# A change to a kernel

A Trainium2 kernel in raw Bass. Each change is traced through the code before it is run; then its result is given, and at the end why.

## The inputs

From the reference program:

~~~python
kernel_name = 'mk_decoder_preln_d1_seqx_r2_da12f2'
~~~

The reference program's inputs, by name, type and shape:

~~~text
x: float32 [8, 224, 512]
ctx_768: float32 [8, 750, 384]
L0_attn_w_qkv: float32 [2048, 512]
L0_attn_w_gated: float32 [1024, 512]
L0_attn_w_proj: float32 [512, 1024]
L0_attn_decay: float32 [8]
L0_xattn_Wq: float32 [512, 512]
L0_xattn_Wk: float32 [384, 512]
L0_xattn_Wv: float32 [384, 512]
L0_xattn_Wo: float32 [512, 512]
L0_xattn_bo: float32 [512]
L0_ffn_w1: float32 [2048, 512]
L0_ffn_b1: float32 [2048]
L0_ffn_w2: float32 [512, 2048]
L0_ffn_b2: float32 [512]
L0_ffn_gamma: float32 [512]
L0_ffn_beta: float32 [512]
~~~

## The kernel

This version passes the check below. Parts that the changes do not touch are left out, as marked.

~~~python
from contextlib import ExitStack
import numpy as np
import concourse.bass as bass
from concourse import mybir
F32 = mybir.dt.float32
F32R = mybir.dt.float32r
BF16 = mybir.dt.bfloat16
ALU = mybir.AluOpType
ACT = mybir.ActivationFunctionType
AX = mybir.AxisListType
NB, T, D = 8, 224, 512
TT = 112
H = 8
DK, DV = 64, 128
SC, DC = 750, 384
ST = 125
NST = SC // ST
KC = D // 128
CC = DC // 128
# ... lines 20 to 37 left out
def build(nc, x, ctx_t, wa, wp, wb, w1, w2, decay, bo, b1, b2, gamma, beta, ident, xpos, bits, out):
    g_scr = nc.dram_tensor("g_scr", (NB, 128, H, T), F32, kind="Internal").ap()
    pw_scr = nc.dram_tensor("pw_scr", (H, T + TT), F32, kind="Internal").ap()
    x1_scr = nc.dram_tensor("x1_scr", (NB, T, D), F32, kind="Internal").ap()
    x2_scr = nc.dram_tensor("x2_scr", (NB, T, D), F32, kind="Internal").ap()
    x2_flat = x2_scr.rearrange("b t d -> (b t) d").rearrange("(n p) d -> n p d", p=128)
    out_flat = out.rearrange("b t d -> (b t) d").rearrange("(n p) d -> n p d", p=128)
    stack = ExitStack()
    with stack:
        def alloc(into, name, shape, dt):
            return into.enter_context(nc.sbuf_tensor(name, shape, dt))
# ... lines 49 to 60 left out
        xb = alloc(pa, "xb", [TT, 2, D], F32)
# ... lines 62 to 77 left out
        gn_ve = small[:, 160:176].rearrange("p (g t h) -> p g t h", g=2, t=2)
        gn_rs = small[:, 176:192].rearrange("p (g t h) -> p g t h", g=2, t=2)
        gn_nm = small[:, 192:208].rearrange("p (g t h) -> p g t h", g=2, t=2)
        w_scan = alloc(pa, "w_scan", [128, 1024], F32)
        qk_raw = alloc(pa, "qk_raw", [128, 2, 2 * T], F32)
        qk_sin = alloc(pa, "qk_sin", [128, 2, 2 * T], F32)
        qk_cos = alloc(pa, "qk_cos", [128, 2, 2 * T], F32)
        land = ExitStack()
        wa_raw = alloc(land, "wa_raw", [128, 2, KC, 512], F32)
        land.close()
        gate = alloc(pa, "gate", [128, H, T], F32)
        s_f = alloc(pa, "s_f", [TT, 2, T + TT], F32)
        s_hi = alloc(pa, "s_hi", [TT, 2, T + TT], F32R)
        s_lo = alloc(pa, "s_lo", [TT, 2, T + TT], F32R)
        alloc(pa, "land_rest", [128, 2 * KC * 512 - H * T - 3 * 2 * (T + TT)], F32)
        g_f = alloc(pa, "g_f", [128, H, T], F32)
        pa.close()
        nrm_rows = nrm[:, :, :, :].rearrange("p t h n -> p (t h n)")
        pw_bit = nrm_rows[0:1, 0:NBIT * H].rearrange("p (b h) -> p b h", b=NBIT)
        pw_dec = nrm_rows[0:1, 64:64 + NBIT * H].rearrange("p (b h) -> p b h", b=NBIT)
        pw_exp = nrm_rows[0:1, 128:128 + NBIT * H].rearrange("p (b h) -> p b h", b=NBIT)
        pw_zero = nrm_rows[0:1, 1024:1024 + H * TT].rearrange("p (h n) -> p h n", h=H)
        pw_row = g_f[0:1, :, :]
        pw_rev = dmat[0:1, :, :]
        d_rev = nrm_rows[:, 0:H * T].rearrange("p (h t) -> p h t", h=H)
        pw = ExitStack()
        wb_hi = alloc(pw, "wb_hi", [128, 14, 512], F32R)
        wb_lo = alloc(pw, "wb_lo", [128, 14, 512], F32R)
        w1_q = alloc(pw, "w1_q", [128, KC, HID], BF16)
        w2_q = alloc(pw, "w2_q", [128, HC, D], BF16)
        wq_inv = alloc(pw, "wq_inv", [128, 2], F32)
        w_mean = alloc(pw, "w_mean", [128, 2], F32)
        pa2 = ExitStack()
        w_raw = alloc(pa2, "w_raw", [128, 2, 2048], F32)
        wp_hi = alloc(pa2, "wp_hi", [128, H, 512], F32R)
        wp_lo = alloc(pa2, "wp_lo", [128, H, 512], F32R)
        g_in = alloc(pa2, "g_in", [128, 2, H, T], F32)
        g_hi = alloc(pa2, "g_hi", [128, 2, H, T], F32R)
        g_lo = alloc(pa2, "g_lo", [128, 2, H, T], F32R)
        xr = alloc(pa2, "xr", [TT, 2, D], F32)
        xo = alloc(pa2, "xo", [TT, 2, D], F32)
        w_t1 = alloc(pa2, "w_t1", [128, 2048], F32)
# ... lines 120 to 125 stand in the diff
        xn2 = alloc(pb, "xn2", [TT, 2, D], F32)
        yt_hi = alloc(pb, "yt_hi", [128, KC, T], F32R)
        yt_lo = alloc(pb, "yt_lo", [128, KC, T], F32R)
        q_hi = alloc(pb, "q_hi", [128, KC, T], F32R)
        q_lo = alloc(pb, "q_lo", [128, KC, T], F32R)
        k_hi = alloc(pb, "k_hi", [128, KC, SC], F32R)
        k_lo = alloc(pb, "k_lo", [128, KC, SC], F32R)
        v_cat = alloc(pb, "v_cat", [ST, NST, 4, 4, DK], F32R)
        ctx_raw = alloc(pb, "ctx_raw", [128, CC, SC], F32)
        o_f = alloc(pb, "o_f", [128, KC, T], F32)
# ... lines 136 to 142 stand in the diff
        bl_rs = small2[:, 18:20]
        negmax = small2[:, 32:48].rearrange("p (t h) -> p t h", t=2)
        rsum = small2[:, 48:64].rearrange("p (t h) -> p t h", t=2)
        rinv = small2[:, 64:80].rearrange("p (t h) -> p t h", t=2)
        pc = ExitStack()
        c_hi = alloc(pc, "c_hi", [128, CC, SC], F32R)
        c_lo = alloc(pc, "c_lo", [128, CC, SC], F32R)
        pc.close()
        prob = alloc(pb, "prob", [TT, 2, 2, SC], F32)
        pt_hi = alloc(pb, "pt_hi", [ST, 3, 2 * T], F32R)
# ... lines 153 to 163 stand in the diff
        xq_t = alloc(ph, "xq_t", [128, 2, KC, 128], BF16)
        h_f = alloc(ph, "h_f", [128, 2, HID], F32)
        h_g = alloc(ph, "h_g", [128, 2, HID], F32)
        hq = alloc(ph, "hq", [128, 2, HID], BF16)
        hq_t = alloc(ph, "hq_t", [128, 2, HC, 128], BF16)
        cout = alloc(ph, "cout", [128, 2, D], F32)
# ... lines 170 to 175 stand in the diff
        const_in = sem("const_in")
        wa_in = [sem("wa_in0"), sem("wa_in1")]
        wa_split_hi = sem("wa_split_hi")
        wa_split_lo = sem("wa_split_lo")
        d_pow = sem("d_pow")
        d_step = sem("d_step")
        d_scr = sem("d_scr")
        d_in = sem("d_in")
        d_mat = sem("d_mat")
        held_dve = sem("held_dve")
        held_pool = sem("held_pool")
        init = sem("init")
        x_in = sem("x_in")
        ln_stats = sem("ln_stats")
        ln_var = sem("ln_var")
        ln_eps = sem("ln_eps")
        ln_rstd = sem("ln_rstd")
        xn_done = sem("xn_done")
        xt_full = sem("xt_full")
        xt_hi_done = sem("xt_hi_done")
        xt_lo_done = sem("xt_lo_done")
        qk_full = sem("qk_full")
        qk_raw_done = sem("qk_raw_done")
        qk_shuf = sem("qk_shuf")
        qk_sin_done = sem("qk_sin_done")
        qk_cos_done = sem("qk_cos_done")
        qk_rot = sem("qk_rot")
        qk_hi_done = sem("qk_hi_done")
        qk_lo_done = sem("qk_lo_done")
        v_full = sem("v_full")
        v_hi_done = sem("v_hi_done")
        v_lo_done = sem("v_lo_done")
        s_full = sem("s_full")
        s_mul = sem("s_mul")
        s_hi_done = sem("s_hi_done")
        s_lo_done = sem("s_lo_done")
        pv_done = sem("pv_done")
        gn_stats = sem("gn_stats")
        gn_var = sem("gn_var")
        gn_eps = sem("gn_eps")
        gn_rstd = sem("gn_rstd")
# ... lines 217 to 232 left out
        wf_q = sem("wf_q")
# ... lines 234 to 240 left out
        x1_out = sem("x1_out")
        bo_in = sem("bo_in")
        b_x_in = sem("b_x_in")
# ... lines 244 to 255 left out
        c_in = sem("c_in")
        c_hi_done = sem("c_hi_done")
        c_lo_done = sem("c_lo_done")
# ... lines 259 to 281 left out
        x2_done = sem("x2_done")
        x2_out = sem("x2_out")
        f_const = sem("f_const")
        f_bias = sem("f_bias")
        f_init = sem("f_init")
        f_in = [sem("f_in0"), sem("f_in1")]
        f_vec = sem("f_vec")
        f_var = sem("f_var")
        f_eps = sem("f_eps")
        f_rstd = sem("f_rstd")
# ... lines 292 to 406 left out
        def a_act():
            act = nc.scalar
            def w_hi_part(n):
                act.wait_ge(wa_in[n % 2], 16 * (n // 2 + 1))
                act.activation(wa_hi[:, :, n, :], wa_raw[:, n % 2, :, :], ACT.Copy).then_inc(wa_split_hi, 1)
# ... lines 412 to 428 left out
                for t in range(2):
                    for h in range(4):
                        bank, cols = head_bank(t, 4 * g + h)
                        m = act.activation(nrm[:, t, 4 * g + h, :], P[:TT, bank, cols], ACT.Identity,
                                           bias=gn_nm[:, g, t, h:h + 1], scale=gn_rs[:, g, t, h:h + 1])
                m.then_inc(nrm_done, 1)
            def w_abs(b, k):
                act.wait_ge(scan_in, 32 * b + 16 * k + 16)
                act.activation(w_scan[:, :], w_scan[:, :], ACT.Abs, accum_out=w_part[:, k:k + 1]).then_inc(scan_abs, 1)
            def body(b, more):
                for u in range(4):
                    if u == 3:
                        w_abs(b, 0)
                    act.wait_ge(v_full, 4 * b + u + 1)
                    act.activation(v_hi[:, u // 2, (u % 2) * 512:(u % 2 + 1) * 512], P[:TT, RING[u], :], ACT.Copy).then_inc(v_hi_done, 1)
                for u in range(4):
                    if u == 3:
                        w_abs(b, 1)
                    act.wait_ge(gate_full, 4 * b + u + 1)
                    act.activation(gate[:, 2 * u:2 * u + 2, :].rearrange("p c t -> p (c t)"), P[:, RING[u], 0:2 * T], ACT.Silu).then_inc(gate_done, 1)
                for h in range(H):
                    act.wait_ge(s_mul, 8 * b + h + 1)
                    if h >= 2:
                        act.wait_ge(pv_done, 8 * b + h - 1)
                    act.activation(s_hi[:, h % 2, :], s_f[:, h % 2, :], ACT.Copy).then_inc(s_hi_done, 1)
                if more:
                    x_hi(b + 1)
                    qk_copy(b + 1, 0)
                normalise(b, 0)
                if more:
                    qk_copy(b + 1, 1)
                    qk_split(b + 1, 0)
                    qk_copy(b + 1, 2)
                normalise(b, 1)
                if more:
                    qk_copy(b + 1, 3)
                    qk_split(b + 1, 1)
                    qk_split(b + 1, 2)
                    qk_split(b + 1, 3)
            act.sem_inc(nrm_done, A_LN0)
            w_hi_part(0)
# ... lines 470 to 485 stand in the diff
            body(NB - 1, False)
        def a_dve():
            dve = nc.vector
            dve.sem_inc(g_done, G0)
            def ln_stats_part(b):
                dve.wait_ge(x_in, 16 * b + 16)
                for t in range(2):
                    dve.bn_stats(ln_st[:, t, :], xb[:, t, :]).then_inc(ln_stats, 1)
                for t in range(2):
                    dve.wait_ge(ln_stats, 2 * b + t + 1)
                    dve.sem_inc(held_dve, 1)
                    dve.bn_aggr(ln_mv[:, t, :], ln_st[:, t, :]).then_inc(ln_var, 1)
            def ln_scale_part(b):
                dve.wait_ge(ln_rstd, b + 1)
                for t in range(2):
                    dve.tensor_scalar(xb[:, t, :], xb[:, t, :], ln_mv[:, t, 0:1], ln_rs[:, t:t + 1], ALU.subtract, ALU.mult).then_inc(xn_done, 1)
            def w_lo_part(n):
                dve.wait_ge(wa_split_hi, n + 1)
                dve.tensor_tensor(wa_lo[:, :, n, :], wa_raw[:, n % 2, :, :], raw(wa_hi[:, :, n, :]), ALU.subtract).then_inc(wa_split_lo, 1)
            def x_lo(b):
                for t in range(2):
                    dve.wait_ge(xt_hi_done, 2 * b + t + 1)
                    tile = slice(t * TT, (t + 1) * TT)
                    dve.tensor_tensor(xt_lo[:, :, tile], P[:, 4 + t, 0:KC * TT].rearrange("p (c t) -> p c t", c=KC),
                                      raw(xt_hi[:, :, tile]), ALU.subtract).then_inc(xt_lo_done, 1)
            def rot_step(b, u):
                if u >= 2:
                    w = u - 2
                    dve.wait_ge(qk_hi_done, 4 * b + w + 1)
                    out_ = qk_lo[:, w // 2, 2 * (w % 2):2 * (w % 2) + 2, :].rearrange("p c t -> p (c t)")
                    hi_ = qk_hi[:, w // 2, 2 * (w % 2):2 * (w % 2) + 2, :].rearrange("p c t -> p (c t)")
                    dve.tensor_tensor(out_, qk_sin[:, w % 2, :], raw(hi_), ALU.subtract).then_inc(qk_lo_done, 1)
                if u < 4:
                    dve.wait_ge(qk_raw_done, 4 * b + u + 1)
                    if u >= 2:
                        dve.wait_ge(qk_lo_done, 4 * b + u - 1)
                    dve.sem_inc(held_dve, 1)
                    dve.stream_shuffle(qk_sin[:, u % 2, :], qk_raw[:, u % 2, :], SWAP).then_inc(qk_shuf, 1)
                    dve.wait_ge(qk_shuf, 4 * b + u + 1)
                    table = tab[:, 2 * (u // 2) + 1, 2 * (u % 2):2 * (u % 2) + 2, :].rearrange("p c t -> p (c t)")
                    dve.tensor_tensor(qk_sin[:, u % 2, :], qk_sin[:, u % 2, :], table, ALU.mult).then_inc(qk_sin_done, 1)
                if 1 <= u < 5:
                    w = u - 1
                    dve.wait_ge(qk_sin_done, 4 * b + w + 1)
                    dve.wait_ge(qk_cos_done, 4 * b + w + 1)
                    dve.tensor_tensor(qk_sin[:, w % 2, :], qk_sin[:, w % 2, :], qk_cos[:, w % 2, :], ALU.add).then_inc(qk_rot, 1)
# ... lines 532 to 545 left out
            def body(b, more):
# ... lines 547 to 549 left out
                    dve.tensor_tensor(v_lo[:, u // 2, half], P[:TT, RING[u], :], raw(v_hi[:, u // 2, half]), ALU.subtract).then_inc(v_lo_done, 1)
                if more:
                    ln_stats_part(b + 1)
                    ln_scale_part(b + 1)
                for h in range(H + 1):
                    if h < H:
                        dve.wait_ge(s_full, 8 * b + h + 1)
                        if h >= 2:
                            dve.wait_ge(s_lo_done, 8 * b + h - 1)
                        dve.tensor_tensor(s_f[:, h % 2, 0:T], P[:TT, RING[h % 4], 0:T], dmat[:, h, :], ALU.mult)
                        dve.tensor_tensor(s_f[:, h % 2, T:T + TT], P[:TT, RING[h % 4], T:T + TT], dmat[:, h, 0:TT], ALU.mult).then_inc(s_mul, 1)
                    if h >= 1:
                        w = h - 1
                        dve.wait_ge(s_hi_done, 8 * b + w + 1)
                        dve.tensor_tensor(s_lo[:, w % 2, :], s_f[:, w % 2, :], raw(s_hi[:, w % 2, :]), ALU.subtract).then_inc(s_lo_done, 1)
                head_stats(b, 0, 0)
                if more:
                    x_lo(b + 1)
                head_stats(b, 0, 1)
                head_mean(b, 0)
                head_stats(b, 1, 0)
                head_stats(b, 1, 1)
                head_mean(b, 1)
                head_shift(b, 0)
                if more:
                    rot_step(b + 1, 0)
                head_shift(b, 1)
                if more:
                    rot_step(b + 1, 1)
                    rot_step(b + 1, 2)
                dve.wait_ge(g_out, 16 * b + 16)
                for u in range(4):
                    dve.wait_ge(t_full, 4 * b + u + 1)
                    dve.wait_ge(gate_done, 4 * b + u + 1)
                    dve.tensor_tensor(g_f[:, 2 * u:2 * u + 2, :].rearrange("p c t -> p (c t)"), P[:, RING[u], 0:2 * T],
                                      gate[:, 2 * u:2 * u + 2, :].rearrange("p c t -> p (c t)"), ALU.mult).then_inc(g_done, 1)
                if more:
                    for u in range(3, 6):
                        rot_step(b + 1, u)
            ln_stats_part(0)
            ln_scale_part(0)
            w_lo_part(0)
# ... lines 592 to 603 stand in the diff
                have = 2 ** k
                more = min(have, T - have)
                dve.wait_ge(d_step, k + 1)
                dve.tensor_tensor(pw_row[:, :, have:have + more], pw_row[:, :, 0:more],
# ... lines 608 to 615 stand in the diff
            with dve.Fori(0, NB - 1) as b:
                body(b, True)
            body(NB - 1, False)
        def a_pe():
            pe = nc.tensor
            def x_transposes(b):
                for t in range(2):
                    pe.wait_ge(xn_done, 2 * b + t + 1)
                    if not isinstance(b, int):
                        pe.wait_ge(s_mul, 8 * b - 1 + t)
                    for c in range(KC):
                        m = pe.transpose(P[:, 4 + t, c * TT:(c + 1) * TT], xb[:, t, c * 128:(c + 1) * 128], idn[:TT, :TT])
                    m.then_inc(xt_full, 1)
            def qk_products(b):
                pe.wait_ge(xt_lo_done, 2 * b + 2)
                for u in range(4):
                    if isinstance(b, int):
                        pe.wait_ge(wa_split_lo, u // 2 + 1)
                    for j in range(2):
                        n = 4 * (u // 2) + 2 * (u % 2) + j
                        for c in range(KC):
                            cols = slice((n % 4) * 128, (n % 4 + 1) * 128)
                            m = mm3(pe, P[:, RING[u], j * T:(j + 1) * T], wa_hi[:, c, n // 4, cols], wa_lo[:, c, n // 4, cols],
                                    xt_hi[:, c, :], xt_lo[:, c, :], c == 0, c == KC - 1)
                    m.then_inc(qk_full, 1)
            def body(b, more):
                for u in range(4):
                    pe.wait_ge(qk_raw_done, 4 * b + u + 1)
                    pe.wait_ge(g_done, G0 + 4 * b - 3 + u)
                    pe.wait_ge(wa_split_lo, 3 + u % 2)
                    t, n = u // 2, 2 + u % 2
                    tile = slice(t * TT, (t + 1) * TT)
                    for c in range(KC):
                        m = mm3(pe, P[:TT, RING[u], :], xt_hi[:, c, tile], xt_lo[:, c, tile], wa_hi[:, c, n, :], wa_lo[:, c, n, :],
                                c == 0, c == KC - 1)
                    m.then_inc(v_full, 1)
                for u in range(4):
                    pe.wait_ge(v_lo_done, 4 * b + u + 1)
                    pe.wait_ge(wa_split_lo, 5 + u // 2)
                    for j in range(2):
                        n = 2 * u + j
                        cols = slice((n % 4) * 128, (n % 4 + 1) * 128)
# ... lines 658 to 700 left out
                            m = pe.transpose(P[:, RING[u], j * T + t * TT:j * T + (t + 1) * TT], nrm[:, t, 2 * u + j, :], idn[:TT, :TT])
                    m.then_inc(t_full, 1)
            pe.wait_ge(ident_in, 16)
            x_transposes(0)
            qk_products(0)
            with pe.Fori(0, NB - 1) as b:
                body(b, True)
            body(NB - 1, False)
        WP_LOADS, WB_LOADS = 2, 4
        W_CUTS = [(0, 4), (4, 7), (7, 10), (10, 14)]
        F_PIECES = [(k, c) for k in range(2) for c in range(4)]
        W_USES = WP_LOADS + WB_LOADS + len(F_PIECES)
        def w_source(n):
            if n < WP_LOADS:
                return wp[n * 512:(n + 1) * 512, :].rearrange("(c p) n -> p c n", p=128), 4, 512
            if n < WP_LOADS + WB_LOADS:
                a, b = W_CUTS[n - WP_LOADS]
                return wb[a * 128:b * 128, :].rearrange("(c p) n -> p c n", p=128), b - a, 512
            k, c = F_PIECES[n - WP_LOADS - WB_LOADS]
            if k == 0:
                return w1[c * 128:(c + 1) * 128, :].rearrange("(c p) n -> p c n", p=128), 1, HID
            return w2[c * 512:(c + 1) * 512, :].rearrange("(c p) n -> p c n", p=128), 4, 512
        def w_place(n):
            _, chunks, width = w_source(n)
            return w_raw[:, n % 2, 0:chunks * width].rearrange("p (c n) -> p c n", c=chunks)
        def w_target(hi, n):
            if n < WP_LOADS:
                return (wp_hi if hi else wp_lo)[:, 4 * n:4 * n + 4, :]
            a, b = W_CUTS[n - WP_LOADS]
            return (wb_hi if hi else wb_lo)[:, a:b, :]
        N_SPLIT = WP_LOADS + WB_LOADS
        W_SPLIT_AT = ((2, 3), (4, 5), (), (), (), (), (), ())
        F_QUANT_AT = ((), (), (0,), (1,), (2,), (3, 4), (5, 6), (7,))
        X10 = 4
        def a2_sync():
            sp = nc.sync
            sp.wait_ge(t_full, 4 * NB)
            sp.wait_ge(g_out, 16 * NB + 16)
            sp.dma_start(xr[:, :, :], x[0].rearrange("(t p) d -> p t d", p=TT)).then_inc(xr_in, 16)
            def pair(j, last):
                for k in range(2):
# ... lines 742 to 747 stand in the diff
                        sp.dma_start(xr[:, :, :], x[2 * j + k + 1].rearrange("(t p) d -> p t d", p=TT)).then_inc(xr_in, 16)
# ... lines 749 to 754 stand in the diff
            pool.wait_ge(g_out, 16 * NB + 16)
            pool.memset(ones[:, :], 1.0).then_inc(ones_done, 1)
            for n in range(WP_LOADS, W_USES):
                pool.wait_ge(w_used[n % 2], n // 2)
                pool.dma_start(w_place(n), w_source(n)[0]).then_inc(w_in[n % 2], 16)
        def w_arrived(eng, n):
            if n < WP_LOADS:
                eng.wait_ge(wp_in[n], 16)
            else:
                eng.wait_ge(w_in[n % 2], 16 * (n // 2))
        def a2_act():
            act = nc.scalar
            def w_hi_part(n):
                w_arrived(act, n)
                act.activation(w_target(True, n), w_place(n), ACT.Copy).then_inc(w_hi_done, 1)
            act.wait_ge(pv_done, 8 * NB)
            for n in range(WP_LOADS):
                w_hi_part(n)
            act.wait_ge(t_full, 4 * NB)
            for b in range(NB):
                act.wait_ge(g_back[b % 2], 16 * (b // 2 + 1))
                if b >= 2:
                    act.wait_ge(y_full, 2 * b - 2)
                act.activation(g_hi[:, b % 2, :, :], g_in[:, b % 2, :, :], ACT.Copy).then_inc(gs_hi, 1)
                for n in W_SPLIT_AT[b]:
                    w_hi_part(n)
        def a2_dve():
            dve = nc.vector
            dve.sem_inc(x1_done, X10)
            def w_lo_part(n):
                dve.wait_ge(w_hi_done, n + 1)
                dve.tensor_tensor(w_target(False, n), w_place(n), raw(w_target(True, n)), ALU.subtract).then_inc(w_used[n % 2], 1)
            def f_quant(m):
                n = N_SPLIT + m
                k, c = F_PIECES[m]
                w_arrived(dve, n)
                if m >= 1:
                    dve.wait_ge(wf_q, 3 * m)
                dve.tensor_scalar(w_t1[:, :], w_raw[:, n % 2, :], wq_inv[:, k:k + 1], -1.0, ALU.mult, ALU.max).then_inc(wf_q, 1)
                dve.wait_ge(wf_q, 3 * m + 1)
                dve.sem_inc(w_used[n % 2], 1)
                dve.tensor_scalar(w_t1[:, :], w_t1[:, :], 1.0, MAGIC, ALU.min, ALU.add).then_inc(wf_q, 1)
                dve.wait_ge(wf_q, 3 * m + 2)
                dst = w1_q[:, c, :] if k == 0 else w2_q[:, 4 * c:4 * c + 4, :].rearrange("p c n -> p (c n)")
                dve.tensor_scalar(dst, w_t1[:, :], MAGIC, None, ALU.subtract).then_inc(wf_q, 1)
            def f_scale():
                dve.wait_ge(wf_tot, 1)
                dve.tensor_scalar(w_mean[:, :], P[:, 4, 0:2], 1.0 / (D * HID), EPS, ALU.mult, ALU.max).then_inc(wf_scale, 1)
# ... lines 803 to 805 left out
            for n in range(WP_LOADS):
                w_lo_part(n)
            for b in range(NB):
# ... lines 809 to 812 left out
                for n in W_SPLIT_AT[b]:
                    w_lo_part(n)
                if b == 0:
                    f_scale()
                for m in F_QUANT_AT[b]:
                    f_quant(m)
            residual_a2(NB - 1)
        def residual_a2(b):
            dve = nc.vector
            dve.wait_ge(xr_in, 16 * b + 16)
            if b >= 1:
                dve.wait_ge(x1_out, 16 * b)
            for t in range(2):
                dve.wait_ge(y_full, 2 * b + t + 1)
                dve.tensor_tensor(xo[:, t, :], P[:TT, 2 * (b % 2) + t, :], xr[:, t, :], ALU.add).then_inc(x1_done, 1)
        def a2_pe():
            pe = nc.tensor
            pe.wait_ge(scan_sum, 2 * NB + 1)
            pe.wait_ge(ones_done, 1)
            pe.wait_ge(g_done, G0 + 4 * NB)
            pe.matmul(P[:, 4, 0:2], ones[:, :], w_acc[:, :], start=True, stop=True).then_inc(wf_tot, 1)
            pe.wait_ge(w_used[0], 1)
            pe.wait_ge(w_used[1], 1)
            def pair(j):
                for k in range(2):
                    pe.wait_ge(gs_lo, 2 * j + k + 1)
                    for t in range(2):
                        pe.wait_ge(x1_done, 4 * j + 2 * k + t + 1)
                        tile = slice(t * TT, (t + 1) * TT)
                        for c in range(H):
                            m = mm3(pe, P[:TT, 2 * k + t, :], g_hi[:, k, c, tile], g_lo[:, k, c, tile], wp_hi[:, c, :], wp_lo[:, c, :],
                                    c == 0, c == H - 1)
                        m.then_inc(y_full, 1)
            with pe.Fori(0, NB // 2 - 1) as j:
                pair(j)
            pair(NB // 2 - 1)
        X20 = 2
        NT = 3 * H
        K_WIDE = (376, 374)
        K_HALF = (slice(0, 376), slice(376, SC))
        KV_BANK = (6, 7, 4, 5)
        on_hi, on_lo = k_hi[:, :, 0:T], k_lo[:, :, 0:T]
        def score_row(t):
            return P[:TT, 2 * t:2 * t + 2, :].rearrange("p b n -> p (b n)")[:, 0:SC]
# ... lines 857 to 873 stand in the diff
            sp.wait_ge(x2_done, X20 + 2 * b + 2)
            sp.dma_start(x2_scr[b].rearrange("(t p) d -> p t d", p=TT), xs[:, :, :]).then_inc(x2_out, 16)
        def b_pool():
            pool = nc.gpsimd
            pool.sem_inc(x2_out, 16)
            def ln(b):
                pool.wait_ge(b_var, 2 * b + 2)
                pool.sem_inc(held_pool, 1)
                pool.tensor_scalar(bl_ve, bl_mv[:, :, 1], EPS, None, ALU.add).then_inc(b_eps, 1)
                pool.wait_ge(b_eps, b + 1)
                pool.tensor_tensor(bl_rs, bl_ve, mhalf[:TT, 0:2], ALU.pow).then_inc(b_rstd, 1)
            def residual(b):
                pool.wait_ge(x2_out, 16 * b + 16)
                for t in range(2):
                    pool.wait_ge(b_xn, 2 * b + t + 1)
                    pool.tensor_tensor(xs[:, t, :], xc[:, t, :], bo_b[:, :], ALU.add).then_inc(b_xbias, 1)
            ln(0)
            with pool.Fori(0, NB - 1) as b:
                residual(b)
                ln(b + 1)
            residual(NB - 1)
        def b_act():
            act = nc.scalar
            def x_hi(b):
                for t in range(2):
                    act.wait_ge(b_xt_full, 2 * b + t + 1)
                    act.activation(yt_hi[:, :, t * TT:(t + 1) * TT],
                                   P[:, 2 + t, 0:KC * TT].rearrange("p (c t) -> p c t", c=KC), ACT.Copy).then_inc(b_xt_hi, 1)
            def q_hi_part(b):
                for u in range(2):
                    act.wait_ge(b_q_full, 2 * b + u + 1)
                    act.activation(q_hi[:, 2 * u:2 * u + 2, :].rearrange("p c t -> p (c t)"), P[:, 4 + u, 0:2 * T], ACT.Copy,
                                   scale=QK_SCALE).then_inc(b_q_hi, 1)
            def c_hi_part(b, c):
                act.activation(c_hi[:, c, :], ctx_raw[:, c, :], ACT.Copy).then_inc(c_hi_done, 1)
            def body(b, prefetch):
                for u in range(8):
                    act.wait_ge(k_full, 8 * b + u + 1)
                    act.activation(k_hi[:, u // 2, K_HALF[u % 2]], P[:, KV_BANK[u % 4], 0:K_WIDE[u % 2]], ACT.Copy).then_inc(k_hi_done, 1)
                for s in range(NST):
                    act.wait_ge(bv_full, NST * b + s + 1)
                    act.activation(v_cat[:, s, :, 0:4:3, :], P[:ST, KV_BANK[s % 4], :].rearrange("p (c j d) -> p c j d", c=4, j=2),
# ... lines 916 to 927 left out
                def o_half(h):
                    act.wait_ge(o_full, NT * b + 3 * h + 3)
                    here, there = slice((h % 2) * DK, (h % 2 + 1) * DK), slice((1 - h % 2) * DK, (2 - h % 2) * DK)
                    act.activation(o_tmp[here, :], P[there, 7, (h % 2) * T:(h % 2 + 1) * T], ACT.Copy).then_inc(o_tmp_done, 1)
# ... lines 932 to 948 left out
                if prefetch:
                    x_hi(b + 1)
                    act.wait_ge(c_in, 16 * b + 32)
# ... lines 952 to 961 left out
            act.wait_ge(c_in, 16)
# ... lines 963 to 968 left out
        def b_dve():
            dve = nc.vector
            def ln_stats_part(b):
                dve.wait_ge(b_x_in, 16 * b + 16)
                for t in range(2):
                    dve.bn_stats(bl_st[:, t, :], xc[:, t, :]).then_inc(b_stats, 1)
# ... lines 975 to 978 left out
            def ln_scale_part(b):
                dve.wait_ge(b_rstd, b + 1)
                for t in range(2):
                    dve.tensor_scalar(xn2[:, t, :], xc[:, t, :], bl_mv[:, t, 0:1], bl_rs[:, t:t + 1], ALU.subtract, ALU.mult).then_inc(b_xn, 1)
# ... lines 983 to 993 left out
            def c_lo_part(b, c):
                dve.wait_ge(c_hi_done, CC * b + c + 1)
                dve.tensor_tensor(c_lo[:, c, :], ctx_raw[:, c, :], raw(c_hi[:, c, :]), ALU.subtract).then_inc(c_lo_done, 1)
            def body(b, prefetch):
# ... lines 998 to 1033 left out
                dve.tensor_copy(r_x[:, :, :, :].rearrange("p t h d -> p (t h) d"),
                                small2[:, 64:80].rearrange("p (n d) -> p n d", d=1).broadcast_to([TT, 2 * H, DK])).then_inc(r_exp, 1)
# ... lines 1036 to 1056 left out
            dve.wait_ge(bo_in, 16)
# ... lines 1058 to 1066 left out
        def b_pe():
# ... lines 1068 to 1084 left out
            def body(b, prefetch):
                for u in range(8):
# ... lines 1087 to 1091 left out
                    for c in range(CC):
                        if u == 0:
                            pe.wait_ge(c_lo_done, CC * b + c + 1)
# ... lines 1095 to 1136 left out
                            q, o = slice((s % 2) * T, (s % 2 + 1) * T), slice((h % 2) * T, (h % 2 + 1) * T)
                            pe.matmul(P[:, 7, o], v, pt_hi[:, g, q], start=s == 0, stop=False)
                            m = pe.matmul(P[:, 7, o], v, pt_lo[:, g, q], start=False, stop=s == NST - 1)
                        m.then_inc(o_full, 1)
                scores(0, 0)
                scores(0, 1)
                for h in range(1, H):
                    scores(h, 0)
                    if h >= 2:
                        outputs(h - 2)
                    transposes(h - 1)
                    scores(h, 1)
                outputs(H - 2)
                transposes(H - 1)
                pe.wait_ge(r_exp, b + 1)
                for t in range(2):
                    for c in range(KC):
                        m = pe.transpose(P[:, t, c * TT:(c + 1) * TT], r_x[:, t, 2 * c:2 * c + 2, :].rearrange("p h d -> p (h d)"),
                                         idn[:TT, :TT])
                    m.then_inc(r_full, 1)
                if prefetch:
                    x_transposes(b + 1)
                outputs(H - 1)
                if prefetch:
                    q_products(b + 1)
                pe.wait_ge(on_lo_done, b + 1)
                for t in range(2):
                    tile = slice(t * TT, (t + 1) * TT)
                    for c in range(KC):
                        m = mm3(pe, P[:TT, t, :], on_hi[:, c, tile], on_lo[:, c, tile], wb_hi[:, WO + c, :], wb_lo[:, WO + c, :],
                                c == 0, c == KC - 1)
                    m.then_inc(z_full, 1)
            pe.wait_ge(x1_done, X10 + 2 * NB)
            x_transposes(0)
            q_products(0)
            with pe.Fori(0, NB - 1) as b:
                body(b, True)
            body(NB - 1, False)
        NV = 13
        NH = 9
        def c_sync():
            sp = nc.sync
# ... lines 1179 to 1188 stand in the diff
                sp.dma_start(cx[:, k, :], x2_flat[t]).then_inc(f_in[k], 16)
            def store(j, k):
                t = 2 * j + k
                sp.wait_ge(f_y, t + 1)
                sp.dma_start(out_flat[t], cout[:, k, :]).then_inc(f_out[k], 16)
            load(1, 0)
            load(1, 1)
            with sp.Fori(0, FT // 2 - 2) as j:
                for k in range(2):
                    store(j, k)
                    load(j + 2, k)
            for j in (FT // 2 - 2, FT // 2 - 1):
                for k in range(2):
                    store(j, k)
            for k in range(2):
# ... lines 1204 to 1210 stand in the diff
            pool.memset(magic[:, :], MAGIC).then_inc(f_init, 1)
            pool.tensor_copy(idb[:, :], idn[:, :]).then_inc(f_init, 1)
            pool.wait_ge(f_const, 32)
            def scale(j, k):
                t = 2 * j + k
                for n in range(2):
                    pool.wait_ge(f_var, 2 * t + n + 1)
                    pool.sem_inc(held_pool, 1)
                    pool.tensor_scalar(cs[:, k, 16 + n:17 + n], cs[:, k, 13 + 2 * n:14 + 2 * n], EPS, None, ALU.add).then_inc(f_eps, 1)
                    pool.wait_ge(f_eps, 2 * t + n + 1)
                    pool.tensor_tensor(cs[:, k, 18 + n:19 + n], cs[:, k, 16 + n:17 + n], mhalf[:, 0:1], ALU.pow).then_inc(f_rstd, 1)
            def affine(j, k):
                t = 2 * j + k
                pool.wait_ge(f_vec, NV * t + 6)
                pool.tensor_tensor(cn[:, k, :], cn[:, k, :], gam_b[:, :], ALU.mult).then_inc(f_gam, 1)
                pool.wait_ge(f_gam, 2 * t + 1)
                pool.tensor_tensor(cn[:, k, :], cn[:, k, :], bet_b[:, :], ALU.add).then_inc(f_gam, 1)
            def residual(j, k):
                pool.wait_ge(f_out[k], 16 * j + 16)
                pool.tensor_tensor(cout[:, k, :], cx[:, k, :], b2_b[:, :], ALU.add).then_inc(f_res, 1)
            def step(j, k):
                scale(j + 1, k)
                residual(j + k, 1 - k)
                affine(j + 1, k)
            scale(0, 0)
            affine(0, 0)
            pool.wait_ge(f_bias, 32)
            residual(0, 0)
            scale(0, 1)
            affine(0, 1)
            with pool.Fori(0, FT // 2 - 1) as j:
                step(j, 0)
                step(j, 1)
            residual(FT // 2 - 1, 1)
        def c_act():
            act = nc.scalar
            act.wait_ge(f_init, 2)
            def x_out(j, k):
                t = 2 * j + k
                act.wait_ge(f_xt_full, t + 1)
                act.activation(xq_t[:, k, :, :].rearrange("p c n -> p (c n)"), bank_bf(6)[:, 0:512], ACT.Copy).then_inc(f_xt, 1)
# ... lines 1252 to 1280 left out
        def c_dve():
            dve = nc.vector
            def normal(j, k, part):
                t = 2 * j + k
                v, base = cs[:, k, :], NV * t
                if part == 0:
                    dve.wait_ge(f_in[k], 16 * j + 16)
                    dve.bn_stats(v[:, 0:6], cx[:, k, :]).then_inc(f_vec, 1)
# ... lines 1289 to 1293 left out
                elif part == 1:
                    dve.wait_ge(f_rstd, 2 * t + 1)
                    dve.tensor_scalar(cn[:, k, :], cx[:, k, :], v[:, 12:13], v[:, 18:19], ALU.subtract, ALU.mult).then_inc(f_vec, 1)
# ... lines 1297 to 1320 left out
            def piece(j, k, q):
# ... lines 1322 to 1324 left out
                dve.scalar_tensor_tensor(h_f[:, k, cols], P[:, q, :], cs[:, k, 24:25], b1_b[:, cols], ALU.mult, ALU.add).then_inc(f_h, 1)
# ... lines 1326 to 1365 left out
            dve.wait_ge(f_bias, 32)
# ... lines 1367 to 1450 left out
def xpos_tables():
    f = np.float32
    scale_vec = (np.arange(0, D, 2, dtype=f) + f(0.4 * D)) / f(1.4 * D)
    pos = np.arange(T, dtype=f)
    scale = scale_vec.astype(np.float64)[None, :] ** (pos[:, None] / f(512.0)).astype(np.float64)
    half = D // 2
    inv_freq = (1.0 / 10000.0 ** (np.arange(half, dtype=np.float64) / half)).astype(f)
    angle = (pos[:, None] * inv_freq[None, :]).astype(np.float64)
    sign = np.where(np.arange(D) % 2 == 0, -1.0, 1.0)
# ... lines 1460 to 1465 left out
def kernel(x, ctx_768, L0_attn_w_qkv, L0_attn_w_gated, L0_attn_w_proj, L0_attn_decay, L0_xattn_Wq, L0_xattn_Wk,
# ... lines 1467 to 1471 left out
    arrays = {
        "x": x, "ctx_t": np.asarray(ctx_768).transpose(0, 2, 1),
        "wa": wa.reshape(D, 6, 512), "wp": np.asarray(L0_attn_w_proj).T,
        "wb": np.concatenate([L0_xattn_Wq, L0_xattn_Wk, L0_xattn_Wv, L0_xattn_Wo], axis=0),
        "w1": np.asarray(L0_ffn_w1).T, "w2": np.asarray(L0_ffn_w2).T,
        "decay": L0_attn_decay, "bo": L0_xattn_bo, "b1": L0_ffn_b1, "b2": L0_ffn_b2,
        "gamma": L0_ffn_gamma, "beta": L0_ffn_beta,
# ... lines 1479 to 1482 left out
    for name, a in arrays.items():
        a = np.ascontiguousarray(a)
        data[f"in_{name}"] = a
        args.append(nc.dram_tensor(f"in_{name}", a.shape, mybir.dt.from_np(a.dtype), kind="ExternalInput").ap())
    out = nc.dram_tensor("out", (NB, T, D), F32, kind="ExternalOutput").ap()
    build(nc, *args, out)
    return run_bass_kernel_spmd(nc, [data], core_ids=[0]).results[0]["out"]
~~~

## The check

Each version is built for the chip and then run in the instruction-level simulator with its race detector on. The run must end, and the outputs must be finite and agree with the reference within bounds. A version can fail by a data race, a semaphore race, a deadlock, NaN or inf, wrong values, a read of memory that it has not written, or a refusal by the build. The simulator fills memory that was never written with NaN and refuses most reads of bytes that still belong to an earlier tile.

## Change 1, to the kernel above

~~~diff
--- before.py
+++ after.py
@@ -120,6 +120,7 @@
         ones = alloc(pa2, "ones", [128, 128], F32)
         pa2.close()
         pb = ExitStack()
+        small2 = alloc(pb, "small2", [TT, 128], F32)
         bo_b = alloc(pb, "bo_b", [TT, D], F32)
         xc = alloc(pb, "xc", [TT, 2, D], F32)
         xs = alloc(pb, "xs", [TT, 2, D], F32)
@@ -136,7 +137,6 @@
         o_tmp = alloc(pb, "o_tmp", [128, T], F32)
         r_b = alloc(pb, "r_b", [128, KC, T], F32)
         r_x = alloc(pb, "r_x", [TT, 2, H, DK], F32)
-        small2 = alloc(pb, "small2", [TT, 128], F32)
         bl_st = small2[:, 0:12].rearrange("p (t n) -> p t n", t=2)
         bl_mv = small2[:, 12:16].rearrange("p (t n) -> p t n", t=2)
         bl_ve = small2[:, 16:18]
@@ -153,11 +153,9 @@
         pt_lo = alloc(pb, "pt_lo", [ST, 3, 2 * T], F32R)
         pb.close()
         ph = ExitStack()
-        gam_b = alloc(ph, "gam_b", [128, D], F32)
-        bet_b = alloc(ph, "bet_b", [128, D], F32)
         b1_b = alloc(ph, "b1_b", [128, HID], F32)
         b2_b = alloc(ph, "b2_b", [128, D], F32)
-        cx = alloc(ph, "cx", [128, 2, D], F32)
+        alloc(ph, "skip_xs", [128, 128], F32)
         cn = alloc(ph, "cn", [128, 2, D], F32)
         cr = alloc(ph, "cr", [128, 2, D], F32)
         xq = alloc(ph, "xq", [128, 2, D], BF16)
@@ -170,6 +168,10 @@
         idb = alloc(ph, "idb", [128, 128], BF16)
         magic = alloc(ph, "magic", [128, 1], F32)
         cs = alloc(ph, "cs", [128, 2, 64], F32)
+        alloc(ph, "skip", [128, 175], F32)
+        cx = alloc(ph, "cx", [128, 2, D], F32)
+        gam_b = alloc(ph, "gam_b", [128, D], F32)
+        bet_b = alloc(ph, "bet_b", [128, D], F32)
         ph.close()
         pw.close()
         ident_in = sem("ident_in")
@@ -470,16 +472,17 @@
             x_hi(0)
             w_hi_part(1)
             qk_copy(0, 0)
+            w_hi_part(2)
             qk_copy(0, 1)
+            w_hi_part(3)
             qk_split(0, 0)
             qk_copy(0, 2)
             qk_split(0, 1)
-            w_hi_part(2)
             qk_copy(0, 3)
+            w_hi_part(4)
             qk_split(0, 2)
             qk_split(0, 3)
-            for n in range(3, 6):
-                w_hi_part(n)
+            w_hi_part(5)
             act.wait_ge(wa_split_lo, 6)
             with act.Fori(0, NB - 1) as b:
                 body(b, True)
@@ -592,12 +595,15 @@
             x_lo(0)
             w_lo_part(1)
             dve.wait_ge(const_in, CONSTS)
-            for u in range(4):
-                rot_step(0, u)
+            rot_step(0, 0)
             w_lo_part(2)
+            rot_step(0, 1)
+            w_lo_part(3)
+            rot_step(0, 2)
+            rot_step(0, 3)
+            w_lo_part(4)
             rot_step(0, 4)
             rot_step(0, 5)
-            w_lo_part(3)
             dve.memset(pw_row[:, :, 0:1], QK_SCALE).then_inc(d_step, 1)
             dve.wait_ge(d_pow, 1)
             for k in range(NBIT):
@@ -608,8 +614,7 @@
                                   pw_bit[:, k, :].rearrange("p (h n) -> p h n", n=1).broadcast_to([1, H, more]), ALU.mult).then_inc(d_step, 1)
             dve.wait_ge(d_step, NBIT + 1)
             dve.tensor_copy(pw_rev, pw_row[:, :, ::-1]).then_inc(d_step, 1)
-            for n in range(4, 6):
-                w_lo_part(n)
+            w_lo_part(5)
             dve.wait_ge(d_in, 16)
             dve.tensor_copy(dmat[:, :, :], d_rev[:, :, ::-1]).then_inc(d_mat, 1)
             dve.wait_ge(d_mat, 1)
@@ -742,6 +747,8 @@
                     if not last:
                         sp.wait_ge(gs_lo, 2 * j + k + 1)
                         sp.dma_start(g_in[:, k, :, :], g_scr[2 * j + k + 2]).then_inc(g_back[k], 16)
+                    if last and k == 1:
+                        b_first_loads()
                     sp.wait_ge(x1_done, X10 + 4 * j + 2 * k + 2)
                     sp.dma_start(x1_scr[2 * j + k].rearrange("(t p) d -> p t d", p=TT), xo[:, :, :]).then_inc(x1_out, 16)
                     if not last or k == 0:
@@ -749,6 +756,12 @@
             with sp.Fori(0, NB // 2 - 1) as j:
                 pair(j, False)
             pair(NB // 2 - 1, True)
+        def b_first_loads():
+            sp = nc.sync
+            sp.wait_ge(wf_q, 21)
+            sp.dma_start(bo_b[:, :], bo.rearrange("(a n) -> a n", a=1).broadcast_to([TT, D])).then_inc(bo_in, 16)
+            sp.wait_ge(x1_out, 16 * (NB - 1))
+            sp.dma_start(xc[:, :, :], x1_scr[0].rearrange("(t p) d -> p t d", p=TT)).then_inc(b_x_in, 16)
         def a2_pool():
             pool = nc.gpsimd
             pool.wait_ge(t_full, 4 * NB)
@@ -857,17 +870,20 @@
         def b_sync():
             sp = nc.sync
             sp.wait_ge(y_full, 2 * NB)
-            sp.wait_ge(wf_q, 24)
+            sp.dma_start(ctx_raw[:, :, :], ctx_t[0].rearrange("(c p) s -> p c s", p=128)).then_inc(c_in, 16)
             sp.wait_ge(x1_out, 16 * NB)
-            sp.dma_start(bo_b[:, :], bo.rearrange("(a n) -> a n", a=1).broadcast_to([TT, D])).then_inc(bo_in, 16)
-            sp.dma_start(xc[:, :, :], x1_scr[0].rearrange("(t p) d -> p t d", p=TT)).then_inc(b_x_in, 16)
-            sp.dma_start(ctx_raw[:, :, :], ctx_t[0].rearrange("(c p) s -> p c s", p=128)).then_inc(c_in, 16)
             with sp.Fori(0, NB - 1) as b:
                 sp.wait_ge(c_lo_done, 3 * b + 3)
                 sp.dma_start(ctx_raw[:, :, :], ctx_t[b + 1].rearrange("(c p) s -> p c s", p=128)).then_inc(c_in, 16)
                 sp.wait_ge(b_xbias, 2 * b + 2)
                 sp.dma_start(xc[:, :, :], x1_scr[b + 1].rearrange("(t p) d -> p t d", p=TT)).then_inc(b_x_in, 16)
                 b_store(b)
+            sp.wait_ge(c_lo_done, 3 * NB)
+            sp.wait_ge(x2_out, 16 * NB)
+            for t in range(2):
+                sp.dma_start(cx[:, t, :], x2_flat[t]).then_inc(f_in[t], 16)
+            for dst, src in ((gam_b, gamma), (bet_b, beta)):
+                sp.dma_start(dst[:, :], src.rearrange("(a n) -> a n", a=1).broadcast_to([128, D])).then_inc(f_const, 16)
             b_store(NB - 1)
         def b_store(b):
             sp = nc.sync
@@ -1179,10 +1195,8 @@
             sp.wait_ge(x2_out, 16 * NB + 16)
             sp.wait_ge(z_full, 2 * NB)
             sp.wait_ge(b_xbias, 2 * NB)
-            for t in range(2):
-                sp.dma_start(cx[:, t, :], x2_flat[t]).then_inc(f_in[t], 16)
-            for dst, src, there in ((gam_b, gamma, f_const), (bet_b, beta, f_const), (b1_b, b1, f_bias), (b2_b, b2, f_bias)):
-                sp.dma_start(dst[:, :], src.rearrange("(a n) -> a n", a=1).broadcast_to([128, src.shape[0]])).then_inc(there, 16)
+            for dst, src in ((b1_b, b1), (b2_b, b2)):
+                sp.dma_start(dst[:, :], src.rearrange("(a n) -> a n", a=1).broadcast_to([128, src.shape[0]])).then_inc(f_bias, 16)
             def load(j, k):
                 t = 2 * j + k
                 sp.wait_ge(f_res, t - 1)
@@ -1204,7 +1218,6 @@
                 sp.wait_ge(f_out[k], 16 * (FT // 2) + 16)
         def c_pool():
             pool = nc.gpsimd
-            pool.wait_ge(x2_out, 16 * NB + 16)
             pool.wait_ge(z_full, 2 * NB)
             pool.sem_inc(f_out[0], 16)
             pool.sem_inc(f_out[1], 16)
~~~

### Trace

1. Hunks in order.
- `small2` moves to the front of `pb`.
- `ph` is laid out anew: `cx`, `gam_b`, `bet_b` go to the end behind `skip`, and `skip_xs` is added.
- ACT and DVE prologue: the `w_hi_part` and `w_lo_part` calls 2..5 are interleaved with the rotary steps (`wa_split_hi`, `wa_split_lo`).
- `a2_sync` calls the new `b_first_loads` (`bo_in`, `b_x_in`), with waits on `wf_q` 21 and `x1_out` 112.
- `b_sync`: the `ctx_raw` load now follows only `y_full`. The `wf_q` 24 wait is removed, and the `x1_out` 128 wait stands after the load.
- The `cx`, `gam_b` and `bet_b` loads move into the end of `b_sync` (`f_in`, `f_const`).
- Of its opening loads `c_sync` keeps only those of `b1_b` and `b2_b`. `c_pool` loses its `x2_out` wait.

2. Prologue interleave: can ACT and DVE wait on each other?
- Piece 2 needs slot 0, so split_lo 1, which DVE gives before the rotary steps. ACT does `qk_copy(0,0)`, then hi 2.
- DVE does `rot_step(0,0)` (raw 1), then lo 2 (hi 3 counts).
- ACT does copy 1 and hi 3 (slot 1, lo 1 done). DVE does rot 1, giving `qk_rot` 1, then lo 3.
- ACT split 0 needs rot 1. DVE rot 2 needs `qk_hi_done` 1, which split 0 gives.
- Split 1 follows rot 2, and copy 3 feeds rot 3.
- ACT hi 4 comes before split 2, and DVE lo 4 comes before rot 4, which needs split 2. Hi 4 needs only lo 2's slot free. No cycle.
- Hi 5 needs lo 3 done, and lo 5 follows the power chain. The loader of `wa_raw` is left out. On the printed lines the interleave runs.

3. Byte map from the end of `pw`, per partition.
- `pa2`: `w_raw` 0..16384 (slot 0 to 8192), `wp_hi` to 32768, `wp_lo` to 49152, `g_in` to 63488, `g_hi` to 77824, `g_lo` to 92160, `xr` to 96256, `xo` 96256..100352, `w_t1` to 108544, `ones` to 109056.
- `pb` after: `small2` 0..512, `bo_b` to 2560, `xc` to 6656, `xs` to 10752, `xn2` to 14848, four 3584-byte tensors to 29184, `k_hi` and `k_lo` to 53184, `v_cat` to 77760, `ctx_raw` to 86760, `o_f` 86784..90368, `o_tmp` to 91264, `r_b` to 94848, `r_x` to 98944, then `c_hi` 98944..107944 and `c_lo` 107968..116968.

4. `b_first_loads`: are `bo_b` and `xc` free?
- Both lie in slot 0. Its last piece is n = 12, m = 6. `wf_q` 21 is 3·7, so m = 6 has ended. Piece 13 is in slot 1 (8192 on).
- `xc` reads `x1_scr[0]`, and `x1_out` 112 means seven stores are complete. The data is there.
- Can SP stall? `wf_q` 21 belongs to DVE step b = 6. The `xr` load for batch 7 was issued at k = 0. DVE lines 809 to 812 are left out, but stores up to batch 6 are already issued. No cycle appears.

5. `small2` and the missing `wf_q` 24 wait.
- `bn_stats` writes `bl_st` in slot 0 from DVE, after DVE itself waited for `wf_q` 19 in `f_quant(6)`.
- `xn2` lies over slot 1. DVE waited `wf_q` 22 after reading it. Pool writes `xs` only after `b_xn`, which is later on DVE. Both are ordered.

6. The early `ctx_raw` load, 77760..86760, covers the tail of `g_hi` and part of `g_lo`. `sp.wait_ge(y_full, 2 * NB)` puts it after PE's last read. The destination itself is safe.

7. What did the old gate on `c_in` protect further on? ACT's `c_hi_part` writes `c_hi` after `act.wait_ge(c_in, 16)` and has no wait of its own. `c_hi` starts at 98944 and covers `xo` bytes 98944..100352 and `w_t1` from 100352.
- `w_t1`: before the ctx load SP passed `x1_done` 4+12+2+2 = 20, the last residual. DVE issues it after `f_quant(7)`, whose middle ops were waited. Its third op reads `w_t1` with `wf_q` 24 not waited; it precedes the residual in DVE order. This one is probably closed.
- `xo`: the last store `sp.dma_start(x1_scr[2 * j + k]..., xo[:, :, :])` reads both halves and raises `x1_out` from 112 to 128. Before the change, SP waited `x1_out` 128 before the ctx load, so `c_in` 16 implied that the read had ended. Now the ctx load is issued right after the store, and the wait for 128 stands behind it.

8. Does another path bring `x1_out` 128 to ACT before its first `c_hi` write?
- `b_xt_full` comes from PE, which waits `x1_done` 20 and `b_xn`. `b_xn` comes from `b_rstd` and `b_x_in`. The `xc` load behind `b_x_in` is issued before the last store, so it carries only 112.
- DVE's `residual_a2(7)` waits `x1_out` 112. Pool's first `x2_out` 16 is its own increment.
- None carries 128. ACT lines 952 to 961 and 963 to 968 are left out; the diff adds no wait there.

9. Does sharing the SP queue order the two?
- The Trainium skill's DMA page (DMA: Bandwidth & Descriptors) says completion is not FIFO per issuing engine and that the completion semaphore is the ordering an author has. It also says that within one queue of one SDMA engine a later completed descriptor implies that an earlier one has finished reading.
- Both transfers have leading dims 112 and 128, so k = 16 each, and silicon would probably be safe. By the semaphores alone the ACT write and the store's read are unordered. It is open which view the detector takes.

10. `ph` layout: `b1_b` 0..8192, `b2_b` to 10240, `skip_xs` to 10752, `cn` to 14848, `cr` to 18944, `xq` to 20992, `xq_t` to 23040, `h_f` to 39424, `h_g` to 55808, `hq` to 64000, `hq_t` to 72192, `cout` to 76288, `idb` to 76544, `magic` to 76548, `cs` 76576..77088, `skip` to 77788, `cx` 77792..81888, `gam_b` to 83936, `bet_b` to 85984.
- The last three lie inside `ctx_raw`. `c_lo_done` 24 ends its readers, since `c_lo` follows `c_hi`.
- `x2_out` 128 is the initial 16 plus seven stores. `x2_flat[0]` and `[1]` need rows 0..255, batches 0 and 1. They are present.

11. `c_pool` without the `x2_out` wait: `magic` and `idb` lie over `v_cat`, and `z_full` 16 ends PE's reads. `cn` now avoids `xs`, which the last store still reads. `b1_b` and `b2_b`, which do cover `xs`, stay behind `x2_out` 144 in `c_sync`. `cout` is written after `f_bias`. Nothing is left open here.

12. Weighing. The rotary interleave, the slot 0 loads and the phase C loads hold. The one open place is ACT's first `c_hi` write over the tail of `xo` while the last `x1_scr` store may still read it. The wait on `x1_out` 128 no longer stands before `c_in`. A data race is forecast; a detector that grants same-queue read order would let the version pass.

Verdict before the run: it fails with a data race (chance of passing: 45 in 100).

### Result

The version passed the check.

## Why change 1 passed

A near version failed with a data race:

~~~text
RaceCondition: Single-core race (core 0)
WRITE(cn) without proper synchronization with prior op READ(xs) that updates x2_out to 144, but this WRITE only waited on x2_out >= 128. The prior op is SDMA packets on HWDGE queue of SP (qSPDynamicHW) engines 0,1,2,3,4,5,6,7,8,9,10,11,12,13,14,15 (#106 on engine 0).
Prior Instruction I-245 :  SP DMACopy wait:S[x2_done]>=18 out=[dt.float32@x2_scr_set+802816:[[512, 112], [57344, 2], [1, 512]]] in=[dt.float32@xs_set:[[1024, 112], [512, 2], [1, 512]]] queue=qSPDynamicHW mode=Copy oob_is_err=True cce_op=AluOpType.bypass single_packet=False ant_dge_precooked=True  update:S[x2_out]+=16
[cut]
~~~

From that version to this one:

~~~diff
--- before.py
+++ after.py
@@ -156,4 +156,5 @@
         b1_b = alloc(ph, "b1_b", [128, HID], F32)
         b2_b = alloc(ph, "b2_b", [128, D], F32)
+        alloc(ph, "skip_xs", [128, 128], F32)
         cn = alloc(ph, "cn", [128, 2, D], F32)
         cr = alloc(ph, "cr", [128, 2, D], F32)
@@ -168,5 +169,5 @@
         magic = alloc(ph, "magic", [128, 1], F32)
         cs = alloc(ph, "cs", [128, 2, 64], F32)
-        alloc(ph, "skip", [128, 303], F32)
+        alloc(ph, "skip", [128, 175], F32)
         cx = alloc(ph, "cx", [128, 2, D], F32)
         gam_b = alloc(ph, "gam_b", [128, D], F32)
~~~

The place nearest to breaking is the first `cn` write. The change moves the `cx` loads ahead of `b_store(NB - 1)` and removes `pool.wait_ge(x2_out, 16 * NB + 16)`. The DVE write to `cn` waits for `f_rstd`, which formerly implied `x2_out` 144. Now the chain carries only the 128 that SP waited for before the `cx` loads, while the last store may still read `xs`.

`alloc(ph, "skip_xs", [128, 128], F32)` keeps the bytes apart. With `small2` in front, `xs` occupies 6656..10752. `b1_b` and `b2_b` end at 10240, so without the skip `cn` begins at 10240 and covers the last 512 bytes of `xs`; with it, `cn` begins at 10752. Shrinking `skip` from 303 to 175 columns holds `cx` at 77792, inside `ctx_raw`.

The near version's message names this pair: `WRITE(cn)` against `READ(xs)` by I-245, waiting `x2_out` >= 128 where 144 was needed. The deciding rule fits the message: overlapping bytes need the store's completion, or that of a later DMA on the same queue and engines.

The `xo` tail under `c_hi` is a different case. The `ctx_raw` load follows the store on SP's queue, both with k = 16. The Trainium skill says that, within one queue of one SDMA engine, a later completed descriptor implies the earlier one has finished reading. That this is what the detector accepts is likely, not shown.

On a chip. No chip run of this version is shown, and a pass in the simulator leaves that open.

The trace in hindsight. Step 12 went wrong in weighing step 9. Step 9 had quoted the DMA page's sentence that a later completed descriptor implies an earlier one has finished reading, and had found k = 16 for both transfers. It then assumed that a detector might count semaphores only. The hazard was a DMA read followed by an ACT write, and `sp.dma_start(ctx_raw[:, :, :], ctx_t[0]...)` stands after the last `xo` store, so the `c_in` wait covers that read by the page's own rule.

Step 11 closed the real risk in half a sentence, "`cn` now avoids `xs`". It named the last store's read of `xs` but did not trace why no wait or queue order covers it: the `cx` loads are issued before the last `xs` store, so queue order gives no cover there, and the removed Pool wait had supplied 144 through `f_rstd`. Comparing the two load-and-store orders would have separated the safe overlap from the unsafe one before the run. The semaphore counts recount correctly.

To carry over. When a change moves a DMA load across a store on the same HWDGE queue, check which of the two is issued first and that both use the same engines. A later load's completion covers the earlier store's read; an earlier load's completion does not, so there the bytes that an engine reuses must be disjoint, or wait for the store's semaphore or for that of a later DMA on the same queue and engines.
